# A change to a kernel

A Trainium2 kernel in raw Bass. Each change is traced through the code before it is run; then its result is given, and at the end why.

## The inputs

From the reference program:

~~~python
kernel_name = 'mk_cond_seq_d2_seqx_r4_4821d2'
~~~

The reference program's inputs, by name, type and shape:

~~~text
x: float32 [8, 512, 256]
cond_256: float32 [8, 64]
L0_cond_norm_w: float32 [256, 64]
L0_cond_up_w: float32 [2048, 256]
L0_cond_down_w: float32 [256, 1024]
L1_cond_attn_gamma_w: float32 [256, 64]
L1_cond_attn_beta_w: float32 [256, 64]
L1_cond_W_q: float32 [256, 256]
L1_cond_W_k: float32 [256, 256]
L1_cond_W_v: float32 [256, 256]
L1_cond_W_o: float32 [256, 256]
L1_cond_attn_alpha_w: float32 [256, 64]
L1_cond_ffn_gamma_w: float32 [256, 64]
L1_cond_ffn_beta_w: float32 [256, 64]
L1_cond_gate_w: float32 [1024, 256]
L1_cond_hidden_w: float32 [1024, 256]
L1_cond_out_w: float32 [256, 1024]
L1_cond_out_b: float32 [256]
L1_cond_ffn_alpha_w: float32 [256, 64]
~~~

## The kernel

This version passes the check below. Parts that the changes do not touch are left out, as marked.

~~~python
import concourse.bass as bass
from concourse import mybir
from contextlib import ExitStack
def cond_seq_kernel(nc, x_tok, xT, condT, vec_wT, up_wT, down_wT, wqT, wkT, wvT, woT, gate_wT, hidden_wT,
                    out_wT, out_b, out):
    f32 = mybir.dt.float32
    f32r = mybir.dt.float32r
    bf16 = mybir.dt.bfloat16
    ALU = mybir.AluOpType
    ACT = mybir.ActivationFunctionType
    AX = mybir.AxisListType
    P = 128
    B = condT.shape[1]
    C = condT.shape[0]
    D = vec_wT.shape[2]
    KD = D // P
    S = xT.shape[0] * P // B
# ... lines 18 to 20 left out
    NH = gate_wT.shape[1] // P
    HD = 16
    G = 4
    J = 4
    GP = G // 2
# ... lines 26 to 29 left out
    PARTS = ((0, 0), (0, 1), (1, 0))
    ROWS = 3 * HD
    SROWS = ROWS + 2
    ctx = ExitStack()
    with ctx:
        def sb(stack, name, shape, dt=f32, side="left"):
            return stack.enter_context(nc.sbuf_tensor(name, shape, dt, side=side))
        def sem(name):
            return ctx.enter_context(nc.semaphore(name))
# ... lines 39 to 43 left out
        single = [ctx.enter_context(nc.psum_tensor(f"bank{i}", [P, W], f32)) for i in range(6)]
        raw_pair = ctx.enter_context(nc.psum_tensor("raw_pair", [P, 2, W], f32))
        psum = [s[:] for s in single] + [raw_pair[:, half, :] for half in range(2)]
# ... lines 47 to 51 left out
        gate_w = [sb(ctx, f"gate_w{i}", [P, KD, NH * P], f32r) for i in range(2)]
        hidden_w = [sb(ctx, f"hidden_w{i}", [P, KD, NH * P], f32r) for i in range(2)]
        out_w = [sb(ctx, f"out_w{i}", [P, NH, D], f32r) for i in range(2)]
# ... lines 55 to 76 left out
        rowmax = sb(ctx, "rowmax", [P, J * T])
        shift = sb(ctx, "shift", [P, 2 * J * T], f32r)
        shift_rows = sb(ctx, "shift_rows", [P, 2 * J * T])
# ... lines 80 to 84 left out
        out_st = up_st[:, 1, :].rearrange("p (k n) -> p k n", k=NH)
# ... lines 86 to 106 left out
        late = [(q_st, wq, wqT), (k_st, wk, wkT), (v_st, wv, wvT), (o_st, wo, woT),
                (hidden_st, hidden_w, hidden_wT), (out_st, out_w, out_wT), (gate_st, gate_w, gate_wT)]
        WO = 3
        CHUNKS = [slice(FF, FF + W), slice(0, W), slice(FF + W, FF + 2 * W), slice(W, 2 * W)]
# ... lines 111 to 149 left out
        pair_full = [sem("bank_a_full"), sem("bank_b_full")]
        pair_free = [sem("bank_a_free"), sem("bank_b_free")]
        q_in_high = sem("q_in_high")
        q_in_low = sem("q_in_low")
        f_in_high = sem("f_in_high")
        f_in_copied = sem("f_in_copied")
        f_in_low = sem("f_in_low")
        qk_high = sem("qk_high")
        stacked = [sem(f"stacked{m}") for m in range(2)]
        raw_full = sem("raw_full")
        raw_read = sem("raw_read")
        raw_one_full = sem("raw_one_full")
        raw_one_read = sem("raw_one_read")
        shift_high = sem("shift_high")
        shift_low = sem("shift_low")
        shift_turned = sem("shift_turned")
        shift_loaded = sem("shift_loaded")
        score_full = sem("score_full")
        exp_done = sem("exp_done")
        pv_done = sem("pv_done")
        o_read = sem("o_read")
        norm_steps = sem("norm_steps")
        on_done = sem("on_done")
        on_high = sem("on_high")
        on_low = sem("on_low")
        x2_done = [sem(f"x2_done{m}") for m in range(2)]
        square3_done = sem("square3_done")
# ... lines 177 to 183 left out
        prod_low = sem("prod_low")
# ... lines 185 to 194 left out
        CREDIT2 = {pair_free[0]: 1, pair_free[1]: 1, raw_read: 1, exp_done: 1, pv_done: 2, o_read: 1, on_low: 1,
                   shift_loaded: 1, prod_low: 1, q_in_low: 1, f_in_low: 2,
                   x2_done[0]: 1, x2_done[1]: 1, y_done: 2, y_stored[0]: 1, y_stored[1]: 1}
        def credited(s, value):
            return value + CREDIT1.get(s, CREDIT2.get(s, 0))
# ... lines 200 to 223 left out
        gate_bank = psum[0:2]
        val_bank = psum[2:4]
        down_bank = psum[5]
        xn_bank = psum[4]
# ... lines 228 to 350 left out
        def pe_tile(pe, n):
            def up(j, part, bank, col, free, full):
# ... lines 353 to 356 left out
                steps = [(a, w, k) for k in range(KD) for a, w in PARTS]
                for i, (a, w, k) in enumerate(steps):
                    last = nc.tensor.matmul(bank[j][:], xs_part[a][:, m % 2, k, :],
                                            up_w[w][:, k, col + j * W:col + (j + 1) * W],
                                            start=(i == 0), stop=(i == len(steps) - 1))
# ... lines 362 to 383 left out
        def dve_tile(dve, n):
# ... lines 385 to 392 left out
            def gate(j):
# ... lines 394 to 401 left out
            if live(n, UP):
                gate(0)
# ... lines 404 to 446 left out
        def load_late_sp(sp, numbers):
            for n in numbers:
                dst, _, src = late[n]
# ... lines 450 to 470 left out
        def late_high_act(act, i):
            n, part = PIECES[i]
            src, dst, _ = late[n]
            act.wait_ge(weight_loaded[n], 2 * J * 16 if n == WO else 16)
            nc.scalar.activation(piece(dst[0], part), piece(src, part), ACT.Copy).then_inc(high_done, 1)
        def late_low_pool(pool, i):
            n, part = PIECES[i]
            src, dst, _ = late[n]
# ... lines 479 to 484 left out
        def xf_of(c):
            return (xa_part, xf_part)[(c + 1) % 2]
# ... lines 487 to 502 left out
        def constants_pool(pool):
            for s, value in list(CREDIT1.items()) + list(CREDIT2.items()):
# ... lines 505 to 511 left out
        def vector_pe(v, k):
            return nc.tensor.matmul(psum[7][:, (v * KD + k) * B:(v * KD + k + 1) * B],
# ... lines 514 to 519 left out
        def vectors_pe(pe):
# ... lines 521 to 526 left out
            for v in range(2):
                last = nc.tensor.matmul(psum[6][0:B, v * D:(v + 1) * D], cond_sb[:], vec_w[:, 5 + v, :],
                                        start=True, stop=True)
            last.then_inc(vectors_done, 1)
        def mean_pe(pe):
            pe.wait_ge(consts_ready, 4)
            pe.wait_ge(down_steps, 1)
            nc.tensor.matmul(psum[5][:, 0:1], ones[:], absum[:], start=True, stop=True).then_inc(mean_summed, 1)
        def vectors_view():
            return psum[7][:, 0:5 * KD * B].rearrange("p (v b) -> p b v", b=B)
# ... lines 537 to 544 left out
        def alphas_dve(dve):
            dve.wait_ge(vectors_done, 3)
            dve.wait_ge(small_loaded, 16 * 2)
            nc.vector.tensor_copy(alpha_sb[:, 0:2, :], psum[6][0:B, :].rearrange("b (a n) -> b a n", a=2)) \
# ... lines 549 to 561 left out
        def down_mean_dve(dve):
            dve.wait_ge(mean_summed, 1)
            nc.vector.tensor_scalar(mean[:], psum[5][:, 0:1], 1.0 / (FF * D), 1e-5, ALU.mult, ALU.max) \
# ... lines 565 to 578 left out
        def phase1_program(eng, tile_step, before):
            for n in range(STEPS):
                before(eng, n)
# ... lines 582 to 587 left out
        HALF_BANK = (psum[3], psum[2])
# ... lines 589 to 592 left out
        def before_sp(sp, n):
            if n == 0:
                load_up_sp(sp, (0,))
            elif n == 1:
                load_up_sp(sp, (1, 2, 3))
            elif n == 2:
                load_down_sp(sp)
                load_late_sp(sp, (0, 1, 2, 3))
            elif n == 3:
                sp.wait_ge(up_low, len(CHUNKS))
                load_late_sp(sp, (4, 5))
            elif n == T + 2:
                sp.wait_ge(down_steps, 6)
                load_late_sp(sp, (6,))
            elif n == 2 * T:
                store_alphas_sp(sp)
            elif n == XA_AT:
# ... lines 610 to 612 left out
            elif n == XA_NEXT_AT:
# ... lines 614 to 617 left out
            elif n >= B * T:
                shift_part_sp(sp, 0, 0, n - B * T)
            elif 0 <= n - STACK_AT < 4:
                sp.wait_ge(stack_ones, 2)
                for w, half, r in STACK_SP[2 * (n - STACK_AT):2 * (n - STACK_AT) + 2]:
                    sp.wait_ge(pair_free[w], credited(pair_free[w], 1))
                    stack_dma(sp, 0, 0, w, half, r)
        def before_act(act, n):
# ... lines 626 to 628 left out
            elif n == 1:
# ... lines 630 to 637 left out
            for w in range(2):
                if n == QK_AT[w] + 1:
                    act.wait_ge(alpha_stored, 16)
                    qk_act(act, 0, w, 0, psum[6 + w])
# ... lines 642 to 656 left out
        def before_pe(pe, n):
            if n == 0:
                scale_pe(pe)
            for w in range(2):
                if n == QK_AT[w]:
                    pe.wait_ge(par_ready, 2)
                    pe.wait_ge(alpha_done, 3)
                    qk_pe(pe, 0, 0, w, 0, psum[6 + w])
# ... lines 665 to 667 left out
        def drain_fill_pe(pe):
            for i in range(DRAIN_FILL):
                nc.tensor.matmul(psum[0][:], wo[0][:, i % GP, 0:P], wo[1][:, 0:2, :].rearrange("p g n -> p (g n)"),
                                 start=(i == 0), stop=(i == DRAIN_FILL - 1))
        def before_dve(dve, n):
# ... lines 673 to 675 left out
            elif n == 1:
                for i in range(1, len(CHUNKS)):
                    up_low_dve(dve, i)
            elif n == STORE:
                vectors_dve(dve)
                alphas_dve(dve)
            for w in range(2):
                if n == QK_AT[w] + 1:
                    qk_dve(dve, 0, w, 0, psum[6 + w])
# ... lines 685 to 690 left out
        hid = [sb(ctx, f"hid{i}", [P, NH, S], f32r) for i in range(2)]
        v_ext = sb(ctx, "v_ext", [P, T, G * J, HD + 1])
        probs = sb(ctx, "probs", [P, 2 * J, S])
# ... lines 694 to 697 left out
        x2 = sb(ctx, "x2", [P, T, D])
        o_sb = sb(ctx, "o_sb", [P, S])
        o_tok = sb(ctx, "o_tok", [P, S])
        o_pair = sb(ctx, "o_pair", [P, S])
        inv_sum = sb(ctx, "inv_sum", [P, S // 32, 1])
        ss3 = sb(ctx, "ss3", [P, T])
        ms3 = sb(ctx, "ms3", [P, T])
# ... lines 705 to 712 stand in the diff
        RAWS = 2 * T
        AHEAD = RAWS + 3
        HALVES = 2 * G * T
        SHIFTS = 8 * 16
        STACK = 12 * 16
        RESERVED = NH - 2
        def staging(m, w, early=False):
            if m == 0 or early:
                return split[:, 2 + w, :], split[:, 6 + w, :]
            return hid[0][:, RESERVED + w, :], hid[1][:, RESERVED + w, :]
        PROJECTION = [(a, m, k) for k in range(KD) for a, m in PARTS]
        def qk_pe(pe, c, m, w, use, bank=None):
            bank = ab[w] if bank is None else bank
            pe.wait_ge(q_in_low, credited(q_in_low, c + 1))
            pe.wait_ge(pair_free[w], credited(pair_free[w], use))
            weight = (wq, wk)[w]
            for i, (a, wp, k) in enumerate(PROJECTION):
                last = nc.tensor.matmul(bank[:], weight[wp][:, k, m * P:(m + 1) * P], xa_of(c)[a][:, k, :],
                                        start=(i == 0), stop=(i == 5))
            last.then_inc(pair_full[w], 1)
        def qk_act(act, m, w, use, bank=None, early=False):
            bank = ab[w] if bank is None else bank
            act.wait_ge(pair_full[w], use + 1)
            nc.scalar.activation(staging(m, w, early)[0], bank[:], ACT.Copy, scale=SOFTMAX_SCALE if w == 0 else 1.0) \
                .then_inc(qk_high, 1)
        def qk_dve(dve, m, w, n, bank=None, early=False):
            bank = ab[w] if bank is None else bank
            dve.wait_ge(qk_high, n + w + 1)
            high, low = staging(m, w, early)
            nc.vector.scalar_tensor_tensor(low, bank[:], SOFTMAX_SCALE if w == 0 else 1.0, high.bitcast(f32),
                                           ALU.mult, ALU.subtract).then_inc(pair_free[w], 1)
        def stacks_of(b, m):
            if (b, m) == (1, 0):
                return hid[0][:, 2:2 + G, :], hid[1][:, 2:2 + G, :]
            return q_stack[:, G * m:G * (m + 1), :], k_stack[:, G * m:G * (m + 1), :]
        def stack_dma(eng, c, m, w, half, r, early=False):
# ... lines 749 to 752 left out
        def stack_sp(sp, c, m, uses, scores=None, all_rows=False, early=False):
            for w in range(2):
                sp.wait_ge(pair_free[w], credited(pair_free[w], uses[w] + 1))
                if scores is not None:
# ... lines 757 to 760 left out
        def stack_act(act, c, m, half, use, scores=None):
            act.wait_ge(pair_free[1], credited(pair_free[1], use + 1))
            if scores is not None:
# ... lines 764 to 766 left out
        def v_pe(pe, c, m, use):
            pe.wait_ge(q_in_low, credited(q_in_low, c + 1))
            pe.wait_ge(pair_free[m], credited(pair_free[m], use))
            for t in range(HALF):
                tok = (m * HALF + t) * P
                for i, (a, wp, k) in enumerate(PROJECTION):
                    last = nc.tensor.matmul(ab[m][:, t * D:(t + 1) * D], xa_of(c)[a][:, k, tok:tok + P],
                                            wv[wp][:, k, :], start=(i == 0), stop=(i == 5))
            last.then_inc(pair_full[m], 1)
        def v_act(act, c, m, use):
            act.wait_ge(pv_done, credited(pv_done, c * 16))
            act.wait_ge(pair_full[m], use + 1)
            nc.scalar.activation(v_ext[:, m * HALF:(m + 1) * HALF, :, 0:HD],
                                 ab[m][:].rearrange("p (t h d) -> p t h d", t=HALF, d=HD), ACT.Copy) \
                .then_inc(pair_free[m], 1)
        AHEAD_FIRST = AHEAD + 1
        LAST_PAUSE = 5
        def raw_of(b, h, ffn):
# ... lines 785 to 789 left out
            return raw_at(b, h + AHEAD_FIRST) if h < HALVES - (AHEAD_FIRST - AHEAD) else None
        def raw_at(b, n):
            return b + n // (RAWS * G), n % (RAWS * G) // RAWS, n % RAWS
        def raw_pe(pe, b, g, e, half):
            slot, qt = 2 * (g % 2) + e // T, e % T
            q_rows, k_rows = stacks_of(b, g // 2)
# ... lines 796 to 799 left out
            rows = slice(64 * half, 64 * half + ROWS)
            mm = nc.tensor.matmul(raw_pair[:, half, :], q_rows[rows, slot, qt * P:(qt + 1) * P],
                                  k_rows[rows, slot, :], start=True, stop=True)
            if half == 0:
                mm.then_inc(raw_full, 1)
        def raw_half_pe(pe, b, g, e, half, n):
            slot, qt = 2 * (g % 2) + e // T, e % T
            q_rows, k_rows = stacks_of(b, g // 2)
            before = b * (RAWS * G) + RAWS * g + e
# ... lines 809 to 812 left out
            else:
                pe.wait_ge(raw_read, credited(raw_read, before))
            rows = slice(64 * half, 64 * half + ROWS)
            nc.tensor.matmul(raw_pair[:, half, :], q_rows[rows, slot, qt * P:(qt + 1) * P],
                             k_rows[rows, slot, :], start=True, stop=True) \
# ... lines 818 to 826 left out
        def shift_dve(dve, b, g):
            n = J * T
# ... lines 829 to 836 left out
        def shift_dma(eng, b, g, part, i):
            row = ROWS + part
            dst = stacks_of(b, g // 2)[0][row:row + 65:64, 2 * (g % 2):2 * (g % 2) + 2, :].rearrange("h s (q i r) -> h s q i r", q=T, r=32)
            first = 32 * i + J * T * part
            eng.dma_start(dst[:, :, :, i, :].bitcast(f32), shift_rows[first:first + J * T, :]) \
# ... lines 842 to 849 left out
                for i in range((P // 32, second)[part]):
                    shift_dma(sp, b, g, part, i)
        def shift_act(act, b, g):
            act.wait_ge(shift_turned, b * G + (g + 1))
            for i in range(P // 64, P // 32):
                shift_dma(act, b, g, 1, i)
        def score_pe(pe, b, g, kt, j):
# ... lines 857 to 874 stand in the diff
                pe.wait_ge(pair_free[m], credited(pair_free[m], v_use[m] + 1))
            pe.wait_ge(exp_done, credited(exp_done, b * 64 + (16 * g + J * (kt + 1))))
            if kt == 0:
                pe.wait_ge(o_read, credited(o_read, b * G + g))
            for j in range(J):
                last = nc.tensor.matmul(o_bank[32 * j:32 * j + HD + 1, :], v_ext[:, kt, J * g + j, :],
                                        probs[:, (kt % 2) * J + j, :], start=(kt == 0), stop=(kt == T - 1))
# ... lines 882 to 903 left out
        def normalise_act(act, b, gp, wo_use=None):
            act.wait_ge(on_done, b * GP + (gp + 1))
            if wo_use is not None:
                act.wait_ge(pair_free[1], credited(pair_free[1], wo_use + 1))
# ... lines 908 to 912 left out
        def bank_view(m):
            return ab[m][:].rearrange("p (t n) -> p t n", t=HALF)
        def halves(tile, m):
            return tile[:, m * HALF:(m + 1) * HALF, :]
        def by_tiles(tile):
            return tile[:].rearrange("p (t n) -> p t n", t=HALF)
        def wo_pe(pe, c, t, use):
            m = t // HALF
            if t == 0:
                pe.wait_ge(on_low, credited(on_low, c * GP + GP))
            if t % HALF == 0:
                pe.wait_ge(pair_free[m], credited(pair_free[m], use))
            steps = [(a, wp, gp) for gp in range(GP) for a, wp in PARTS]
            for i, (a, wp, gp) in enumerate(steps):
                last = nc.tensor.matmul(ab[m][:, (t % HALF) * D:(t % HALF + 1) * D],
                                        split[:, 4 * a + gp, t * P:(t + 1) * P], wo[wp][:, gp, :],
                                        start=(i == 0), stop=(i == len(steps) - 1))
            if t % HALF == HALF - 1:
                last.then_inc(pair_full[m], 1)
        def wo_dve(dve, c, m, use):
            dve.wait_ge(aalpha_loaded, (c + 1) * 16)
            dve.wait_ge(pair_full[m], use + 1)
            dve.wait_ge(y_done, credited(y_done, 2 * c - 1 + m))
            nc.vector.tensor_tensor(by_tiles(scratch[m]), bank_view(m),
                                    aalpha[:].unsqueeze(1).broadcast_to([P, HALF, D]), ALU.mult) \
                .then_inc(pair_free[m], 1)
        def x2_dve(dve, c, m, use, rows=None):
            dve.wait_ge(x1_loaded, (c + 1) * 16)
            if rows is None:
                dve.wait_ge(y_stored[m], credited(y_stored[m], c * 16))
            dve.wait_ge(pair_free[m], credited(pair_free[m], use + 1))
            nc.vector.tensor_tensor(halves(rows or x2, m), halves(x1_in, m), by_tiles(scratch[m]), ALU.add) \
                .then_inc(x2_done[m], 1)
        def squares_act(act, c, m, rows=None, junk=None):
            act.wait_ge(x2_done[m], credited(x2_done[m], c + 1))
            for t in range(m * HALF, (m + 1) * HALF):
                last = nc.scalar.activation((junk or scratch[m])[:, (t % HALF) * D:(t % HALF + 1) * D], (rows or x2)[:, t, :],
# ... lines 950 to 958 left out
        def scaled_wo_pool(pool, step):
            halves_of = [x_in[:, 2 * n:2 * n + 2, :, :].rearrange("p t k n -> p t (k n)") for n in range(2)]
            scale = aalpha[:].unsqueeze(1).broadcast_to([P, GP, D])
            if step < 2:
                pool.wait_ge(aalpha_loaded, B * 16)
                nc.gpsimd.tensor_tensor(halves_of[step], wo[step][:].bitcast(f32), scale, ALU.mult) \
                    .then_inc(alpha_product, 1)
            elif step == 2:
# ... lines 967 to 980 left out
        def normed_dve(dve, c, rows=None, normed=None):
            dve.wait_ge(rstd3_done, c + 1)
            for t in range(HALF):
                last = nc.vector.tensor_scalar((normed or normed_rows)(t), (rows or x2)[:, t, :], rstd3[:, t:t + 1], None, ALU.mult)
            last.then_inc(xn3_done, 1)
        def normed_act(act, c, rows=None, normed=None):
            act.wait_ge(rstd3_done, c + 1)
            for t in range(HALF, T):
                last = nc.scalar.activation((normed or normed_rows)(t), (rows or x2)[:, t, :], ACT.Copy,
                                            scale=rstd3[:, t:t + 1])
            last.then_inc(xn3_done, 1)
        def bias_pool(pool, c, rows=None):
            pool.wait_ge(fbias_loaded, (c + 1) * 16)
            pool.wait_ge(xn3_done, 2 * c + 2)
            rows = rows or x2
            nc.gpsimd.tensor_tensor(rows[:], rows[:], fbias[:].unsqueeze(1).broadcast_to([P, T, D]), ALU.add) \
                .then_inc(x2_biased, 1)
        def xf_pe(pe, c, use, normed=None):
            pe.wait_ge(xn3_done, 2 * c + 2)
            for k in (0, 1) if normed else (1, 0):
                pe.wait_ge(pair_free[k], credited(pair_free[k], use[k]))
                for t in range(T):
                    last = nc.tensor.transpose(ab[k][:, t * P:(t + 1) * P], (normed or normed_rows)(t)[:, k * P:(k + 1) * P],
                                               ident[:])
                last.then_inc(pair_full[k], 1)
        def affine_dve(dve, c):
            nc.vector.tensor_copy(affine[:], par[:, c, FGAM:FGAM + 2 * KD]).then_inc(affine_ready, 1)
        def xf_dve(dve, c, use):
            dve.wait_ge(pair_free[1], credited(pair_free[1], use[1] + 1))
            nc.vector.tensor_copy(xf_of(c)[0][:, 1, :].rearrange("p (t n) -> p t n", t=T), x_in[:, :, 1, :]) \
                .then_inc(f_in_copied, 1)
        def affine_rows_act(act, c, k):
            nc.scalar.activation(x_in[:, :, k, :], ab[k][:].rearrange("p (t n) -> p t n", t=T), ACT.Identity,
                                 bias=affine[:, KD + k:KD + k + 1], scale=affine[:, k:k + 1]).then_inc(pair_free[k], 1)
        def rounded_rows_act(act, c, k):
            nc.scalar.activation(xf_of(c)[0][:, k, :], ab[k][:], ACT.Identity,
                                 bias=affine[:, KD + k:KD + k + 1], scale=affine[:, k:k + 1]) \
                .then_inc((f_in_high, f_in_copied)[k], 1)
        def xf_act(act, c, use, splits):
            act.wait_ge(affine_ready, c + 1)
            act.wait_ge(q_in_low, credited(q_in_low, splits))
            act.wait_ge(pair_full[1], use[1] + 1)
            affine_rows_act(act, c, 1)
            act.wait_ge(pair_full[0], use[0] + 1)
            rounded_rows_act(act, c, 0)
            affine_rows_act(act, c, 0)
        def last_xf_act(act, c, use):
            act.wait_ge(affine_ready, c + 1)
            act.wait_ge(q_in_low, credited(q_in_low, B))
            act.wait_ge(pair_full[0], use[0] + 1)
            rounded_rows_act(act, c, 0)
            affine_rows_act(act, c, 0)
        def xf_pool(pool, c, use, order):
            for k in order:
                pool.wait_ge(pair_free[k], credited(pair_free[k], use[k] + 1))
                if k == 1:
                    pool.wait_ge(f_in_copied, c + 1)
                nc.gpsimd.tensor_tensor(xf_of(c)[1][:, k, :].rearrange("p (t n) -> p t n", t=T), x_in[:, :, k, :],
# ... lines 1039 to 1045 stand in the diff
            pe.wait_ge(f_in_copied, c + 1)
            pe.wait_ge(pair_free[n], credited(pair_free[n], use + (max(f - 1, 0) if spare else f)))
            weight = (gate_w, hidden_w)[n]
            for i, (a, wp, k) in enumerate([(a, wp, k) for a, wp in PARTS for k in order]):
                if n == 0 and f == 0 and a == 1:
                    pe.wait_ge(f_in_low, credited(f_in_low, KD * c + (order.index(k) + 1)))
                last = nc.tensor.matmul(work_bank(n, f, spare)[:], weight[wp][:, k, f * P:(f + 1) * P], xf_of(c)[a][:, k, :],
                                        start=(i == 0), stop=(i == 5))
            last.then_inc(pair_full[n], 1)
        def gate_act(act, c, f, use, spare=False):
            act.wait_ge(pair_full[0], use + (f + 1))
            if f > 0:
                act.wait_ge(pair_free[1], credited(pair_free[1], use + f))
            nc.scalar.activation(scratch[0][:], work_bank(0, f, spare)[:], ACT.Tanh, scale=0.5).then_inc(tanh_done, 1)
        def gate_dve(dve, c, f, spare=False):
            dve.wait_ge(tanh_done, c * NH + (f + 1))
            nc.vector.scalar_tensor_tensor(scratch[0][:], scratch[0][:], 1.0, work_bank(0, f, spare)[:], ALU.add, ALU.mult) \
                .then_inc(pair_free[0], 1)
        def product_dve(dve, c, f, use, spare=False):
            dve.wait_ge(pair_free[0], credited(pair_free[0], use + (f + 1)))
            dve.wait_ge(prod_low, credited(prod_low, c * NH + f))
            dve.wait_ge(pair_full[1], use + (f + 1))
            nc.vector.scalar_tensor_tensor(scratch[1][:], scratch[0][:], 0.5, work_bank(1, f, spare)[:], ALU.mult, ALU.mult) \
                .then_inc(pair_free[1], 1)
        def product_act(act, c, f, use, staged):
            if f == RESERVED:
                act.wait_ge(stacked[1], staged * STACK)
            act.wait_ge(pair_free[1], credited(pair_free[1], use + (f + 1)))
            nc.scalar.activation(hid[0][:, f, :], scratch[1][:], ACT.Copy).then_inc(prod_high, 1)
        def product_pool(pool, c, f):
            pool.wait_ge(prod_high, c * NH + (f + 1))
            nc.gpsimd.tensor_tensor(hid[1][:, f, :], scratch[1][:], hid[0][:, f, :].bitcast(f32), ALU.subtract) \
# ... lines 1078 to 1085 stand in the diff
            for i in range(half * n, half * n + n):
                a, wp, f = steps[i]
                last = nc.tensor.matmul(ab[m][:, (t % HALF) * D:(t % HALF + 1) * D], hid[a][:, f, t * P:(t + 1) * P],
# ... lines 1089 to 1094 stand in the diff
            dve.wait_ge(pair_full[m], use + 1)
            nc.vector.tensor_tensor(by_tiles(scratch[m]), bank_view(m),
                                    fscale[:].unsqueeze(1).broadcast_to([P, HALF, D]), ALU.mult).then_inc(pair_free[m], 1)
        def out_pool(pool, c, m, use):
            pool.wait_ge(x2_biased, c + 1)
            pool.wait_ge(pair_free[m], credited(pair_free[m], use + 1))
# ... lines 1101 to 1107 stand in the diff
        def plan(ffn, following):
            table = [[] for _ in range(HALVES)]
            if ffn:
                table[0] = [("qk", 1, 0), ("qk", 1, 1)]
                for m in range(2):
                    table[V_AT[m]] = [("v", m)]
            else:
                table[0] = [("v", 0)]
                table[3] = [("v", 1)]
            if following:
                for w in range(2):
                    table[(QK0_AT if ffn else QK0_FIRST)[w]] = [("qk", 0, w)]
            if ffn:
                table[WO_AT] = [("wo", 0), ("wo", 1)]
                table[WO_AT + 1] = [("wo", 2), ("wo", 3)]
                table[XF_AT] = [("xf",)]
                for f in range(NH):
# ... lines 1125 to 1136 stand in the diff
                orders = ["qk1", "v", "wo"] + qk0 + ["xf"], ["qk1", "wo", "v", "xf"] + qk0
            else:
                orders = ["v"] + qk0, ["v"] + qk0
            at = {stage: tuple(order.index(stage) for order in orders) for stage in orders[0]}
            n = len(orders[0])
            at["hidden"] = n
            at["out"] = n + NH
            return at, (n + NH + 1 if ffn else n)
# ... lines 1145 to 1150 left out
        def fill_behind_pe(pe, u, at):
            pe.wait_ge(pair_free[1], credited(pair_free[1], u + at["xf"][1] + 1))
            for i in range(FILL):
                nc.tensor.matmul(ab[1][:], wo[0][:, i % GP, 0:P], wo[1][:, 0:2, :].rearrange("p g n -> p (g n)"),
                                 start=(i == 0), stop=(i == FILL - 1))
        def fill_last_pe(pe, h, u, at):
            if h == LAST_FILLS[0]:
                pe.wait_ge(pair_free[0], credited(pair_free[0], u + at["wo"][0] + 1))
            for i in range(LAST_FILL):
                nc.tensor.matmul(ab[0][:], wo[0][:, i % GP, 0:P], wo[1][:, 0:2, :].rearrange("p g n -> p (g n)"),
                                 start=(i == 0), stop=(i == LAST_FILL - 1))
        def fill_pe(pe, h, u, at, count):
            if h == FILL_NEXT:
                pe.wait_ge(pair_free[0], credited(pair_free[0], u + at["qk0"][0] + 1))
            for i in range(count):
                nc.tensor.matmul(ab[0][:], wo[0][:, i % GP, 0:P], wo[1][:, 0:2, :].rearrange("p g n -> p (g n)"),
# ... lines 1167 to 1171 left out
        def excursion_pe(pe, b, h, ffn, following):
            g, kt = h // 2 // T, h // 2 % T
            raws = raw_of(b, h, ffn) is not None
            if raws:
                rb, rg, e = raw_of(b, h, ffn)
            for x in range(2):
                score_pe(pe, b, g, kt, 2 * (h % 2) + x)
                if raws and ffn:
# ... lines 1180 to 1185 stand in the diff
                if not ffn and h == 1:
                    pe.wait_ge(pair_free[1], credited(pair_free[1], 2))
                excursion_pe(pe, b, h, ffn, following)
                if not ffn and h == 2:
                    turn_pe(pe, B * T - 1)
                if not ffn and h == 3:
                    pe.wait_ge(xa_done, credited(xa_done, B * T))
                n = h // 2
                if h % 2 == 0 and (n > 0 or ffn):
                    pb, pg = last_of(b, n // T) if n % T == 0 else (b, n // T)
                    values_pe(pe, pb, pg, (n - 1) % T, both(u, at["v"]) if n in (1, 1 + HALF) else None)
                if not ffn and not table[h] and (h % 2 == 1 and h > 1 or h in LONG_FILLS):
                    fill_pe(pe, h, u, at, LONG_FILLS.get(h, FILL))
                if not following and h == XF_AT + 1:
                    fill_behind_pe(pe, u, at)
                if not following and h in LAST_FILLS:
                    fill_last_pe(pe, h, u, at)
                for p in table[h]:
                    if p[0] == "qk":
                        qk_pe(pe, b if p[1] == 1 else b + 1, p[1], p[2], u + at[f"qk{p[1]}"][p[2]])
                    elif p[0] == "v":
                        v_pe(pe, b, p[1], u + at["v"][p[1]])
                    elif p[0] == "wo":
# ... lines 1209 to 1223 stand in the diff
                    elif p[0] == "qk" and p[1:] != (1, 0):
                        if not ffn and p[2] == 0:
                            act.wait_ge(stacked[1], STACK)
                        qk_act(act, p[1], p[2], u + at[f"qk{p[1]}"][p[2]])
                if ffn and h == V_AT[1] + 1:
                    v_act(act, b, 1, u + at["v"][1])
                for x in range(2):
                    exp_act(act, b, g, kt, 2 * (h % 2) + x)
                if not following and h in (14, 22):
                    shift_act(act, b, h // 8 + 1)
                for p in done:
                    if p[0] == "hidden":
                        product_act(act, b - 1, p[1], u + at["hidden"], b + 1)
                        if not following and p[1] == 3:
# ... lines 1238 to 1251 left out
                if following > 1 and h == SPLIT_NEXT:
# ... lines 1253 to 1258 left out
                if ffn and h == WO_AT + 3:
                    normed_act(act, b - 1)
                if ffn and h == XF_AT:
                    xf_act(act, b - 1, both(u, at["xf"]), b + 2 if following else b + 1)
                if ffn and following and h in (TO_STACK, TO_STACK + 1):
                    stack_act(act, b + 1, 0, h - TO_STACK, u + at["qk0"][1], b * 64 + 32)
        def dve_batch(dve, b, u, ffn, following):
# ... lines 1266 to 1272 stand in the diff
                    elif ffn and p == ("qk", 0, 0):
                        qk_dve(dve, 0, 0, 4 * b + 4)
                    elif p[0] == "wo" and p[1] % HALF == HALF - 1:
                        wo_dve(dve, b - 1, p[1] // HALF, u + at["wo"][p[1] // HALF])
                        if p[1] == T - 1:
                            x2_dve(dve, b - 1, 1, u + at["wo"][1])
                    elif p[0] == "hidden":
                        product_dve(dve, b - 1, p[1], u + at["hidden"])
                    elif p[0] == "out" and p[1] % HALF == HALF - 1 and p[2] == 1:
                        out_dve(dve, b - 1, p[1] // HALF, u + at["out"])
# ... lines 1283 to 1287 left out
                if h < HALVES and raw_of(b, h, ffn) is not None:
# ... lines 1289 to 1303 left out
                for p in done:
                    if p[0] == "gate":
                        gate_dve(dve, b - 1, p[1])
                    elif p == ("qk", 1, 1):
                        qk_dve(dve, 1, 1, 4 * b + 2)
                    elif not ffn and p == ("qk", 0, 0):
                        qk_dve(dve, 0, 0, 4 * b + 4)
                if h < HALVES and h % 8 == 0 and (g > 0 or ffn):
# ... lines 1312 to 1316 left out
                if h == 0 and ffn:
                    turn_dve(dve, b - 1, GP - 1)
                if h % 8 == 1 and g > 0:
                    divide_dve(dve, b, g - 1)
                if h % 8 == 2 and g == 2:
                    turn_dve(dve, b, 0)
        def pool_batch(pool, b, u, ffn, following):
# ... lines 1324 to 1330 stand in the diff
                    normalise_pool(pool, b, 0)
                if following > 1 and h == SPLIT_NEXT:
                    split_xa_pool(pool, b + 2)
                if ffn and h == WO_AT + 3:
                    rstd_pool(pool, b - 1)
                if ffn and h == XF_AT:
                    xf_pool(pool, b - 1, both(u, at["xf"]), (1, 0))
                    bias_pool(pool, b - 1)
                for p in done:
                    if p[0] == "hidden":
                        product_pool(pool, b - 1, p[1])
                        if not following and p[1] < 4:
                            scaled_wo_pool(pool, p[1])
                    elif p[0] == "out" and p[1] % HALF == HALF - 1 and p[2] == 1:
                        out_pool(pool, b - 1, p[1] // HALF, u + at["out"])
# ... lines 1346 to 1353 left out
        def sp_store(sp, c):
            for m in range(2):
                sp.wait_ge(y_done, credited(y_done, 2 * c + (m + 1)))
                sp.dma_start(out[c, m * HALF * P:(m + 1) * HALF * P, :].rearrange("(t p) n -> p t n", p=P),
                             halves(x2, m)).then_inc(y_stored[m], 16)
        def sp_batch(sp, b, u, ffn, following):
            at = uses(ffn, following)[0]
# ... lines 1361 to 1366 left out
            if ffn:
                sp.wait_ge(f_in_low, credited(f_in_low, b * KD))
# ... lines 1369 to 1371 left out
            if following > 1:
# ... lines 1373 to 1377 left out
            if ffn:
                shift_sp(sp, b, 2, P // 32 if following else P // 64)
            if ffn and following:
# ... lines 1381 to 1383 left out
            shift_sp(sp, b, 3, P // 32 if following else P // 64)
            if following:
# ... lines 1386 to 1390 left out
        LAST_BANKS = (psum[2], psum[5], psum[6], psum[7])
# ... lines 1392 to 1408 left out
        def act_before(act):
# ... lines 1410 to 1415 left out
            nc.scalar.activation(exp_junk[:], minus_half[:, 0:1], ACT.Exp)
# ... lines 1417 to 1421 left out
        def act_after(act):
# ... lines 1423 to 1427 left out
            for f in range(NH):
# ... lines 1429 to 1439 left out
        def pool_after(pool):
# ... lines 1441 to 1444 left out
            for f in range(NH):
# ... lines 1446 to 1459 left out
        LAST_WO_BANKS = (psum[6], psum[7], psum[3], psum[1])
        def last_wo_pe(pe, gp, part):
            for t in range(T):
                a, wp = part
                last = nc.tensor.matmul(LAST_WO_BANKS[t][:, 0:D], split[:, 4 * a + gp, t * P:(t + 1) * P], wo[wp][:, gp, :],
                                        start=(gp == 0 and part == PARTS[0]), stop=(gp == GP - 1 and part == PARTS[-1]))
                if gp == GP - 1 and part == PARTS[-1]:
                    last.then_inc(last_wo_full, 1)
        def last_x2_dve(dve, t):
# ... lines 1469 to 1472 left out
            if t % HALF == HALF - 1:
                last.then_inc(x2_done[t // HALF], 1)
        def fill_last(pe, count):
            for i in range(count):
                nc.tensor.matmul(psum[2][:], wo[0][:, i % GP, 0:P], wo[1][:].rearrange("p g n -> p (g n)"),
                                 start=(i == 0), stop=(i == count - 1))
        def last_out_pe(pe, t, half):
            pe.wait_ge(prod_low, credited(prod_low, (B - 1) * NH + NH // 2 * (half + 1)))
            steps = [(a, wp, f) for f in range(NH) for a, wp in PARTS]
            n = len(steps) // 2
            for i in range(half * n, half * n + n):
                a, wp, f = steps[i]
                last = nc.tensor.matmul(LAST_BANKS[t][:, 0:D], hid[a][:, f, t * P:(t + 1) * P], out_w[wp][:, f, :],
                                        start=(i == 0), stop=(i == len(steps) - 1))
            if half == 1:
                last.then_inc(out_full, 1)
        def first_hidden_pe(pe, c):
            pe.wait_ge(f_in_high, c + 1)
            pe.wait_ge(f_in_copied, c + 1)
            for parts in (PARTS[:2], PARTS[2:]):
                if parts == PARTS[2:]:
                    pe.wait_ge(f_in_low, credited(f_in_low, KD * (c + 1)))
                for n, weight in enumerate((gate_w, hidden_w)):
                    for i, (a, wp, k) in enumerate([(a, wp, k) for a, wp in parts for k in range(KD)]):
                        last = nc.tensor.matmul(work_bank(n, 0, True)[:], weight[wp][:, k, 0:P], xf_of(c)[a][:, k, :],
                                                start=(parts == PARTS[:2] and i == 0),
                                                stop=(parts == PARTS[2:] and i == KD - 1))
                    if parts == PARTS[2:]:
                        last.then_inc(pair_full[n], 1)
        def pe_after(pe):
            values_pe(pe, B - 1, G - 1, T - 1)
            pe.wait_ge(raw_read, credited(raw_read, B * RAWS * G))
            pe.wait_ge(pair_free[0], credited(pair_free[0], END))
            pe.wait_ge(scaled_low, 1)
            pe.wait_ge(on_low, credited(on_low, (B - 1) * GP + 1))
            for part in PARTS:
# ... lines 1509 to 1513 left out
            for part in PARTS[:2]:
                last_wo_pe(pe, GP - 1, part)
            pe.wait_ge(on_low, credited(on_low, B * GP))
            last_wo_pe(pe, GP - 1, PARTS[2])
# ... lines 1518 to 1523 left out
            for f in range(1, NH):
                for n in range(2):
                    hidden_pe(pe, B - 1, n, f, END + 1, True)
# ... lines 1527 to 1553 left out
        def last_xf_dve(dve):
            c = B - 1
            dve.wait_ge(affine_ready, c + 1)
            dve.wait_ge(pair_full[1], END + 1)
            scale, bias = affine[:, 1:2], affine[:, KD + 1:KD + 2]
            nc.vector.tensor_scalar(xf_of(c)[0][:, 1, :], ab[1][:], scale, bias, ALU.mult, ALU.add) \
                .then_inc(f_in_copied, 1)
            nc.vector.tensor_scalar(x_in[:, :, 1, :], ab[1][:].rearrange("p (t n) -> p t n", t=T), scale, bias,
                                    ALU.mult, ALU.add).then_inc(pair_free[1], 1)
            dve.wait_ge(pair_free[0], credited(pair_free[0], END + 1))
            nc.vector.tensor_tensor(xf_of(c)[1][:, 0, :].rearrange("p (t n) -> p t n", t=T), x_in[:, :, 0, :],
                                    xf_of(c)[0][:, 0, :].rearrange("p (t n) -> p t n", t=T).bitcast(f32),
                                    ALU.subtract).then_inc(f_in_low, 1)
# ... lines 1567 to 1587 left out
        with nc.Block() as block:
            @block.sync
            def _(sp):
                phase2_program(sp, sp_before, sp_batch, sp_after)
            @block.scalar
            def _(act):
                phase2_program(act, act_before, act_batch, act_after)
            @block.gpsimd
            def _(pool):
                phase2_program(pool, pool_before, pool_batch, pool_after)
            @block.tensor
            def _(pe):
                phase2_program(pe, pe_before, pe_batch, pe_after)
            @block.vector
            def _(dve):
# ... lines 1603 to 1634 left out
~~~

## The check

Each version is built for the chip and then run in the instruction-level simulator with its race detector on. The run must end, and the outputs must be finite and agree with the reference within bounds. A version can fail by a data race, a semaphore race, a deadlock, NaN or inf, wrong values, a read of memory that it has not written, or a refusal by the build. The simulator fills memory that was never written with NaN and refuses most reads of bytes that still belong to an earlier tile. The race detector takes semaphore waits and drains, with what follows from them, as order. Queue order serves between TensorE's matmuls and transposes, except in the row-tile case below; on another engine it does not order a compute instruction's write after an earlier compute instruction's read, whatever the distance. It also counts as data races, when nothing orders them, two engines on one PSUM bank and 32-partition quadrant, reads included; two matmuls from different row tiles of one tiling mode into one bank and quadrant; and two Pool instructions in which different Q7 cores both read or both write the same 16 partitions, the cores being counted from each operand's start partition. A wait on an engine's compute instruction covers its earlier compute instructions. Most reads of SBUF or PSUM bytes last written under another tensor's name are refused, padding included.

## Change 1, to the kernel above

~~~diff
--- before.py
+++ after.py
@@ -705,8 +705,9 @@
         affine = sb(ctx, "affine", [P, 2 * KD])
         rstd3 = sb(ctx, "rstd3", [P, T])
         scratch = [sb(ctx, f"scratch{i}", [P, W]) for i in range(2)]
-        score_bank = psum[0:3]
+        score_bank = psum[0:2]
         ab = psum[3:5]
+        turn_bank = (psum[2], psum[3], psum[4])
         o_bank = psum[5]
         SOFTMAX_SCALE = HD ** -0.5
         HALF = T // 2
@@ -857,18 +858,18 @@
             half, slot = j % 2, 2 * (g % 2) + j // 2
             q_rows, k_rows = stacks_of(b, g // 2)
             c = 16 * g + J * kt + j
-            pe.wait_ge(exp_done, credited(exp_done, b * 64 + (c - 2 if c >= 3 else 0)))
+            pe.wait_ge(exp_done, credited(exp_done, max(b * 64 + c - 1, 0)))
             if kt == 0 and j == 0:
                 pe.wait_ge(shift_loaded, credited(shift_loaded, (b * G + (g + 1)) * SHIFTS))
             rows = slice(64 * half, 64 * half + SROWS)
-            nc.tensor.matmul(score_bank[c % 3][:], k_rows[rows, slot, kt * P:(kt + 1) * P], q_rows[rows, slot, :],
+            nc.tensor.matmul(score_bank[c % 2][:], k_rows[rows, slot, kt * P:(kt + 1) * P], q_rows[rows, slot, :],
                              start=True, stop=True).then_inc(score_full, 1)
         def exp_act(act, b, g, kt, j):
             if j == 0:
                 act.wait_ge(pv_done, credited(pv_done, b * 16 + (4 * g + kt - 1)))
             c = 16 * g + J * kt + j
             act.wait_ge(score_full, b * 64 + (c + 1))
-            nc.scalar.activation(probs[:, (kt % 2) * J + j, :], score_bank[c % 3][:], ACT.Exp).then_inc(exp_done, 1)
+            nc.scalar.activation(probs[:, (kt % 2) * J + j, :], score_bank[c % 2][:], ACT.Exp).then_inc(exp_done, 1)
         def values_pe(pe, b, g, kt, v_use=None):
             if v_use is not None:
                 m = kt // HALF
@@ -1039,7 +1040,37 @@
                                         xf_of(c)[0][:, k, :].rearrange("p (t n) -> p t n", t=T).bitcast(f32),
                                         ALU.subtract).then_inc(f_in_low, 1)
         def work_bank(n, f, spare):
-            return psum[n] if spare and f % 2 == 0 else ab[n]
+            if spare:
+                return psum[n] if f % 2 == 0 else ab[n]
+            return turn_bank[(2 * f + n) % 3]
+        LOWER, UPPER = slice(0, 64), slice(64, 128)
+        def hidden_free_pe(pe, c, n, f, use):
+            if n == 0 and f > 1:
+                pe.wait_ge(pair_free[1], credited(pair_free[1], use + f - 1))
+            elif n == 0 and f == 1:
+                pe.wait_ge(pair_free[1], credited(pair_free[1], use))
+            elif n == 1:
+                pe.wait_ge(pair_free[0], credited(pair_free[0], use + f))
+        def hidden_lower_pe(pe, c, n, f, use):
+            hidden_free_pe(pe, c, n, f, use)
+            if n == 0 and f == 0:
+                pe.wait_ge(f_in_high, c + 1)
+                pe.wait_ge(f_in_copied, c + 1)
+            weight = (gate_w, hidden_w)[n]
+            for i, (a, wp, k) in enumerate([(a, wp, k) for a, wp in PARTS for k in (1, 0)]):
+                if n == 0 and f == 0 and a == 1:
+                    pe.wait_ge(f_in_low, credited(f_in_low, KD * c + (2 - k)))
+                nc.tensor.matmul(work_bank(n, f, False)[:], weight[wp][LOWER, k, f * P:(f + 1) * P],
+                                 xf_of(c)[a][LOWER, k, :], start=(i == 0), stop=False)
+                yield
+        def hidden_upper_pe(pe, c, n, f, use):
+            weight = (gate_w, hidden_w)[n]
+            for i, (a, wp, k) in enumerate([(a, wp, k) for a, wp in PARTS for k in (1, 0)]):
+                last = nc.tensor.matmul(work_bank(n, f, False)[:], weight[wp][UPPER, k, f * P:(f + 1) * P],
+                                        xf_of(c)[a][UPPER, k, :], start=False, stop=(i == 5))
+                if i == 5:
+                    last.then_inc(pair_full[n], 1)
+                yield
         def hidden_pe(pe, c, n, f, use, spare=False):
             order = (0, 1) if spare else (1, 0)
             pe.wait_ge(f_in_high, c + 1)
@@ -1078,8 +1109,7 @@
                 .then_inc(prod_low, 1)
         def out_pe(pe, c, t, half, use):
             m = t // HALF
-            if half == 0 and t % HALF == 0:
-                pe.wait_ge(pair_free[m], credited(pair_free[m], use))
+            out_free_pe(pe, t, half, use - NH)
             pe.wait_ge(prod_low, credited(prod_low, c * NH + NH // 2 * (half + 1)))
             steps = [(a, wp, f) for f in range(NH) for a, wp in PARTS]
             n = len(steps) // 2
@@ -1089,6 +1119,42 @@
                                         out_w[wp][:, f, :], start=(i == 0), stop=(i == len(steps) - 1))
             if t % HALF == HALF - 1 and half == 1:
                 last.then_inc(pair_full[m], 1)
+        def out_steps(half):
+            steps = [(a, wp, f) for f in range(NH) for a, wp in PARTS]
+            n = len(steps) // 2
+            return list(enumerate(steps))[half * n:half * n + n]
+        def out_half_pe(c, t, i, step, rows):
+            a, wp, f = step
+            return nc.tensor.matmul(ab[t // HALF][:, (t % HALF) * D:(t % HALF + 1) * D],
+                                    hid[a][rows, f, t * P:(t + 1) * P], out_w[wp][rows, f, :],
+                                    start=(rows == LOWER and i == 0), stop=(rows == UPPER and i == len(PARTS) * NH - 1))
+        def out_free_pe(pe, t, half, hidden_use):
+            if half == 0 and t == 0:
+                pe.wait_ge(pair_free[1], credited(pair_free[1], hidden_use + NH - 1))
+            elif half == 0 and t == HALF:
+                pe.wait_ge(pair_free[0], credited(pair_free[0], hidden_use + NH))
+        def out_lower_pe(pe, c, t, half, hidden_use):
+            out_free_pe(pe, t, half, hidden_use)
+            pe.wait_ge(prod_low, credited(prod_low, c * NH + NH // 2 * (half + 1)))
+            for n, (i, step) in enumerate(out_steps(half)):
+                out_half_pe(c, t, i, step, LOWER)
+                if n % 2 == 1:
+                    yield
+        def out_upper_pe(pe, c, t, half):
+            for n, (i, step) in enumerate(out_steps(half)):
+                last = out_half_pe(c, t, i, step, UPPER)
+                if half == 1 and t % HALF == HALF - 1 and n == len(out_steps(half)) - 1:
+                    last.then_inc(pair_full[t // HALF], 1)
+                if n % 2 == 1:
+                    yield
+        def beside_pe(lower, upper):
+            for _ in range(6):
+                for half in (lower, upper):
+                    if half is not None:
+                        next(half)
+            for half in (lower, upper):
+                if half is not None:
+                    next(half, None)
         def out_dve(dve, c, m, use):
             dve.wait_ge(fscale_loaded, (c + 1) * 16)
             dve.wait_ge(prod_low, credited(prod_low, c * NH + NH))
@@ -1101,7 +1167,7 @@
             nc.gpsimd.tensor_tensor(halves(x2, m), halves(x2, m), by_tiles(scratch[m]), ALU.add).then_inc(y_done, 1)
         WO_AT = 2
         QK0_FIRST, QK0_AT, V_AT, TO_STACK = (5, 7), (5, 7), (1, 4), 16
-        OUT_PIECES = ([(0, 0)], [(2, 0)], [(0, 1)], [(1, 0)], [(1, 1)], [(2, 1)], [(3, 0)], [(3, 1)])
+        OUT_PIECES = ((0, 0), (2, 0), (0, 1), (2, 1), (1, 0), (3, 0), (1, 1), (3, 1))
         LAST_PIECES = ((0, 0), (0, 1), (1, 0), (1, 1), (2, 0), (2, 1), (3, 0), (3, 1))
         LAST_OUT_AT = (25, 27, 29, 31)
         XF_AT, FFN_AT, OUT_AT, SPLIT_NEXT = 6, 8, 24, 25
@@ -1125,12 +1191,17 @@
                     table[FFN_AT + 2 * f] = [("gate", f)]
                     table[FFN_AT + 2 * f + 1] = [("hidden", f)]
                 if following:
-                    for n, pieces in enumerate(OUT_PIECES):
-                        table[OUT_AT + n] = [("out", t, half) for t, half in pieces]
+                    for n, (t, half) in enumerate(OUT_PIECES):
+                        table[OUT_AT + n] = [("out", t, half)]
                 else:
                     for h, (t, half) in zip(LAST_OUT_AT, LAST_PIECES):
                         table[h] = [("out", t, half)]
             return table
+        def finished(table, following, h):
+            before = table[h - 1] if h > 0 else []
+            skewed = ("gate", "hidden", "out") if following else ("gate", "hidden")
+            done = [p for p in (table[h - 2] if h > 1 else []) if p[0] in skewed]
+            return done + [p for p in before if p[0] not in skewed or h == HALVES]
         def uses(ffn, following):
             qk0 = ["qk0"] * (following > 0)
             if ffn:
@@ -1180,6 +1251,14 @@
                     raw_pe(pe, rb, rg, e, 1 - x)
                 elif raws:
                     raw_half_pe(pe, rb, rg, e, 1 - x, h)
+        def lower_pe(pe, b, p, u, at):
+            if p[0] == "out":
+                return out_lower_pe(pe, b - 1, p[1], p[2], u + at["hidden"])
+            return hidden_lower_pe(pe, b - 1, 0 if p[0] == "gate" else 1, p[1], u + at["hidden"])
+        def upper_pe(pe, b, p, u, at):
+            if p[0] == "out":
+                return out_upper_pe(pe, b - 1, p[1], p[2])
+            return hidden_upper_pe(pe, b - 1, 0 if p[0] == "gate" else 1, p[1], u + at["hidden"])
         def pe_batch(pe, b, u, ffn, following):
             table, at = plan(ffn, following), uses(ffn, following)[0]
             for h in range(HALVES):
@@ -1209,15 +1288,18 @@
                         wo_pe(pe, b - 1, p[1], u + at["wo"][p[1] // HALF])
                     elif p[0] == "xf":
                         xf_pe(pe, b - 1, both(u, at["xf"]))
-                    elif p[0] == "out":
+                    elif p[0] == "out" and not following:
                         out_pe(pe, b - 1, p[1], p[2], u + at["out"])
                     else:
-                        hidden_pe(pe, b - 1, 0 if p[0] == "gate" else 1, p[1], u + at["hidden"])
+                        lower = lower_pe(pe, b, p, u, at)
+                        beside_pe(lower, None if h == FFN_AT else upper_pe(pe, b, table[h - 1][0], u, at))
+                if ffn and h == (HALVES - 1 if following else OUT_AT):
+                    beside_pe(None, upper_pe(pe, b, table[h if following else h - 1][0], u, at))
         def act_batch(act, b, u, ffn, following):
             table, at = plan(ffn, following), uses(ffn, following)[0]
             for h in range(HALVES):
                 g, kt = h // 2 // T, h // 2 % T
-                done = table[h - 1] if h > 0 else []
+                done = finished(table, following, h)
                 for p in done:
                     if p[0] == "gate":
                         gate_act(act, b - 1, p[1], u + at["hidden"])
@@ -1266,7 +1348,7 @@
             table, at = plan(ffn, following), uses(ffn, following)[0]
             for h in range(HALVES + 1):
                 g = h // 2 // T
-                done = table[h - 1] if h > 0 else []
+                done = finished(table, following, h)
                 for p in done:
                     if p == ("qk", 0, 1):
                         qk_dve(dve, 0, 1, 4 * b + 4)
@@ -1324,7 +1406,7 @@
             table, at = plan(ffn, following), uses(ffn, following)[0]
             for h in range(HALVES + 1):
                 g = h // 2 // T
-                done = table[h - 1] if h > 0 else []
+                done = finished(table, following, h)
                 if ffn and h == 1:
                     normalise_pool(pool, b - 1, GP - 1)
                 if g == 2 and h % 8 == 4:
~~~

### Trace

1. The hunks, in order.
- `score_bank` shrinks to `psum[0:2]`; new `turn_bank = (psum[2], psum[3], psum[4])`, overlapping `ab = psum[3:5]`.
- `score_pe`/`exp_act`: bank `c % 2`; the `exp_done` wait becomes `max(b*64 + c - 1, 0)`.
- `work_bank` without `spare` returns `turn_bank[(2f+n) % 3]`; new `hidden_free_pe`, `hidden_lower_pe` (rows 0:64) and `hidden_upper_pe` (rows 64:128).
- `out_pe` waits through `out_free_pe`; new `out_half_pe`, `out_lower_pe`, `out_upper_pe`, `beside_pe`.
- `OUT_PIECES` reordered; `finished` delays the consumers of gate, hidden (and out when following) by one more step.
- `pe_batch` issues lower of step h beside upper of step h-1, plus one trailing upper.
- `act_batch`, `dve_batch`, `pool_batch` use `finished`.

2. Sizes. `stop=(i == 5)` with three `PARTS` gives KD = 2, D = 256. `b * 64` scores = 16·G, with `c = 16g + J·kt + j`, gives T = 4, HALF = 2, HALVES = 32. FFN_AT = 8 and OUT_AT = 24 give NH = 8. Batch 0 has no ffn, so the new code first runs at b = 1, h = 8.

3. Score banks. `exp_done` has credit 1, but `credited` adds it to the value, so the wait means that many real increments. Score c reuses the bank of score c-2, whose exp is increment number b·64 + c - 1.
- c = 0, b = 0: wait 0, nothing to protect in phase 2.
- c = 2: wait 1, exp 0 done.
- c = 63: wait 62, exp 61 done.
- b = 1, c = 0: wait 63, exp 62 of batch 0 done, bank 0.
The count matches the reuse distance. Can it deadlock? `exp_act` for c-2 needs `score_full` c-1, issued earlier on PE, so not by itself. The entry from phase 1 into `psum[0:2]` is in left-out lines.

4. Bank rotation. (f, n) → index (2f+n) % 3: gate0 psum[2], hidden0 psum[3], gate1 psum[4], hidden1 psum[2], gate2 psum[3], and at the end gate7 (14 % 3 = 2) psum[4], hidden7 (15 % 3 = 0) psum[2].
- hidden1 reuses gate0's bank and waits `pair_free[0] >= use + 1`, the increment of `gate_dve(0)`, which follows `tanh_done`. Both readers are covered.
- gate2 reuses hidden0's bank and waits `pair_free[1] >= use + 1`, from `product_dve(0)`.
- gate1 on ab[1] waits `pair_free[1] >= use`; hidden0 on ab[0] waits `pair_free[0] >= use`. These cover the xf reads.
- gate0 on psum[2] has no free wait. Its previous user is hidden7 of the earlier batch, read by `product_dve(7)`, and PE has since waited on later `pair_free[1]` counts in `qk_pe` and `xf_pe`.
The write-after-read side closes on these lines.

5. Issue order on PE. `beside_pe` alternates `next(lower)` and `next(upper)` six times.
- h = 8: upper is None. Six matmuls on rows 0:64 go into psum[2], `start=(i == 0)`, `stop=False`, and none carries `then_inc`.
- h = 9: lower hidden0 (rows 0:64, psum[3]) alternates with upper gate0 (rows 64:128, psum[2]).
- h = 10: lower gate1 (psum[4]) beside upper hidden0 (psum[3]).
Within one step the two halves are in different banks. Each operand starts at partition 0 or 64 for both `weight` and `xf_of`, so the tile position is legal, and the output spans all 128 partitions, 512 columns.

6. Lower and upper of the same group. Gate0's lower matmuls (row tile 0:64) and upper matmuls (row tile 64:128) both write the whole of psum[2], all four quadrants. Both are 64-row tiles with all 128 output partitions, so one tiling mode. The Trainium skill, page "PSUM — Partial Sum Buffer", says different row tiles cannot use one bank at the same time and software must synchronise them; the check states that queue order does not serve across row tiles. So is there a semaphore chain from the last lower matmul (h = 8) to the first upper matmul (h = 9)?

A wait on a PE instruction covers earlier PE instructions, so a chain needs a PE increment issued after lower gate0, then a wait on it or its consequence before upper gate0. PE instructions between the two, besides the first lower matmul of hidden0, which carries no `then_inc`:
- `excursion_pe` at h = 9: `score_pe` for c = 18 and 19 (g = 1, kt = 0, j = 2, 3; c = 2h + x), each incrementing `score_full`, and `raw_pe`.
- h odd, so no `values_pe`; fills apply only to `not ffn` or other steps.
- `hidden_free_pe(n=1, f=0)`.

Waits in that stretch:
- score c = 18 waits `exp_done >= b·64 + 17`: exp of c = 16, whose score was issued at h = 8 before lower gate0.
- score c = 19 waits `b·64 + 18`: exp of c = 17, also issued in the excursion of h = 8, ahead of the table work.
- `pair_free[0] >= use`: the xf increment from ACT at h = 6, depending on PE work of h = 6.
None of these follows a PE instruction issued after lower gate0.

7. The raw path. With ffn, `raw_pe` at x = 0 issues half 1 and at x = 1 half 0, which carries `raw_full`. The waits of `raw_pe` are left out. By the printed increments, the only `raw_full` increment after lower gate0 is on the last matmul of the h = 9 excursion; a wait placed ahead of a raw matmul at h = 9 can only depend on the `raw_full` of h = 8, issued before lower gate0. `hidden_upper_pe` itself contains no wait. On the printed lines, the upper matmuls into psum[2] are unordered against the lower ones.

8. Even steps. At h = 10, upper hidden0 follows lower hidden0 of h = 9. `values_pe` at n = 5 waits `exp_done` for kt = 0 of g = 1, value b·64 + 16 + 4 = 20, exp of c = 19, scored in the h = 9 excursion before lower hidden0. `hidden_free_pe(0, 1)` waits on the xf count. Again no cover. The pattern repeats to h = 24, where upper hidden7 runs.

9. Out pieces, when following. Order t = 0, 2, 0, 2, 1, 3, 1, 3 alternates ab[0] and ab[1]. At h = 26, lower (0,1) writes ab[0] after upper (0,0) wrote it at h = 25, and the same reasoning applies; at h = 31, the trailing upper (3,1) follows lower (3,1) into ab[1] with no instruction between them at all. For values: `start` of (1,0) at h = 28 clears ab[0]'s bits after upper (0,1) at h = 27; (3,0) at h = 29 starts after upper (2,1) at h = 28. The sums hold. `out_free_pe` at t = 0 waits `product_dve(6)`, reader of hidden6 (13 % 3 = 1, psum[3]); at t = 2 it waits `gate_dve(7)`, reader of psum[4]. Both match.

10. Deadlock check. `gate_act(0)` moves to h = 10 and needs `pair_full[0]` from upper gate0 at h = 9; lower hidden1 at h = 11 needs `gate_dve(0)` at h = 10. Scores at h = 10 need exps of h = 9 only. No cycle appears. `finished` at h = 32 returns table[30] and table[31], so the last out consumers still run.

11. Weighing. Counts, reuse waits and accumulation flags check out, and the operands look legal. The first fault met is the pair of row tiles writing psum[2] at b = 1, h = 8 and 9 with no semaphore order, present on every schedule and repeated for each group; the back-to-back pair at h = 31 is the plainest case when a batch has both ffn and following. A build refusal is a distant second. The forecast is a data race on a PSUM bank.

Verdict before the run: it fails with a data race (chance of passing: 12 in 100).

### Result

The version failed with a data race.

~~~text
PsumBankConflict: PSUM bank conflict (core 0): PE WRITE(bank2) and the earlier PE WRITE(bank2) both use PSUM bank 2, partitions 0-31, and nothing orders them: the earlier instruction is PE instruction #1553 and engine PE is only synchronized with PE instructions through #1543. PSUM collision: two Tensor Engine matmuls from different row tiles (stationary operands at SBUF partitions 0 and 64, tiling mode 64x128) write the same PSUM bank quadrant (partitions 0-127 and 0-127) without ordering. The PE array runs different row tiles of one tiling mode concurrently; on trn2 this is NRT error 1004 (PSUM_COLLISION) at 4 or more fp32 columns per matmul and silently wrong sums at 1-2 columns.
Prior Instruction I-6468 :  PE Matmult wait:S[f_in_low]>=4 out=[dt.float32@bank2_set:[[512, 128], [1, 512]]] in=[dt.float32r@xf_part1_set:[[1024, 64], [1, 512]], dt.float32r@gate_w0_set:[[2048, 64], [1, 128]]] start_tensor_calc=False stop_tensor_calc=False tile_size=(64, 128) tile_position=(0, 0) 
Current Instruction I-6478 :  PE Matmult out=[dt.float32@bank2_set:[[512, 128], [1, 512]]] in=[dt.float32r@xf_part0_set+66048:[[1024, 64], [1, 512]], dt.float32r@gate_w0_set+132096:[[2048, 64], [1, 128]]] start_tensor_calc=False stop_tensor_calc=False tile_size=(64, 128) tile_position=(64, 0) 
~~~

## Trying a fix

Steps 6 and 7 found this fault: I-6468 is a matmul of `hidden_lower_pe`, I-6478 of `hidden_upper_pe`, both for gate 0 into `psum[2]`. A repair must order every reused bank between steps, step 9's upper-to-lower reuse and the trailing upper included, while each pair stays unwaited.

~~~diff
--- before.py
+++ after.py
@@ -1045,4 +1045,5 @@
             return turn_bank[(2 * f + n) % 3]
         LOWER, UPPER = slice(0, 64), slice(64, 128)
+        lower_done = sem("lower_done")
         def hidden_free_pe(pe, c, n, f, use):
             if n == 0 and f > 1:
@@ -1061,6 +1062,8 @@
                 if n == 0 and f == 0 and a == 1:
                     pe.wait_ge(f_in_low, credited(f_in_low, KD * c + (2 - k)))
-                nc.tensor.matmul(work_bank(n, f, False)[:], weight[wp][LOWER, k, f * P:(f + 1) * P],
-                                 xf_of(c)[a][LOWER, k, :], start=(i == 0), stop=False)
+                last = nc.tensor.matmul(work_bank(n, f, False)[:], weight[wp][LOWER, k, f * P:(f + 1) * P],
+                                        xf_of(c)[a][LOWER, k, :], start=(i == 0), stop=False)
+                if i == 5:
+                    last.then_inc(lower_done, 1)
                 yield
         def hidden_upper_pe(pe, c, n, f, use):
@@ -1138,5 +1141,7 @@
             pe.wait_ge(prod_low, credited(prod_low, c * NH + NH // 2 * (half + 1)))
             for n, (i, step) in enumerate(out_steps(half)):
-                out_half_pe(c, t, i, step, LOWER)
+                last = out_half_pe(c, t, i, step, LOWER)
+                if n == len(out_steps(half)) - 1:
+                    last.then_inc(lower_done, 1)
                 if n % 2 == 1:
                     yield
@@ -1148,10 +1153,12 @@
                 if n % 2 == 1:
                     yield
-        def beside_pe(lower, upper):
+        def beside_pe(pe, lower, upper, steps_done):
+            if upper is not None:
+                pe.wait_ge(lower_done, steps_done)
             for _ in range(6):
-                for half in (lower, upper):
+                for half in (upper, lower):
                     if half is not None:
                         next(half)
-            for half in (lower, upper):
+            for half in (upper, lower):
                 if half is not None:
                     next(half, None)
@@ -1293,7 +1300,9 @@
                     else:
                         lower = lower_pe(pe, b, p, u, at)
-                        beside_pe(lower, None if h == FFN_AT else upper_pe(pe, b, table[h - 1][0], u, at))
+                        beside_pe(pe, lower, None if h == FFN_AT else upper_pe(pe, b, table[h - 1][0], u, at),
+                                  (b - 1) * (HALVES - FFN_AT) + h - FFN_AT)
                 if ffn and h == (HALVES - 1 if following else OUT_AT):
-                    beside_pe(None, upper_pe(pe, b, table[h if following else h - 1][0], u, at))
+                    beside_pe(pe, None, upper_pe(pe, b, table[h if following else h - 1][0], u, at),
+                              (b - 1) * (HALVES - FFN_AT) + (h + 1 if following else h) - FFN_AT)
         def act_batch(act, b, u, ffn, following):
             table, at = plan(ffn, following), uses(ffn, following)[0]
~~~

With the upper half issued first, the last lower matmul ends each pair, so waiting on its count covers both halves of the step before. Counts run 24 per following batch: 1 at h = 9, 24 for the trailing upper, and 16 for the last batch's. PE waits only on its own earlier matmuls, so no cycle forms. The main risk is left-out code, such as the split at `SPLIT_NEXT`, meeting the delayed hidden reads, or a first use of `psum[2]` left unordered. Chance of passing: 72 in 100.

The patched version passed the check.

The run confirms that the patched version passes every check of the simulator; it was not run on a chip. The patch cures the fault with real completion order between steps and keeps each pair side by side. It gives up overlap between one step's row-tile matmuls and the next step's, and swaps the order within a pair.

## Why change 1 failed

Different row tiles of one tiling mode may not write one PSUM bank at the same time, and queue order does not keep them apart; the check states this, and so does the Trainium skill, page "PSUM — Partial Sum Buffer". Before the change `hidden_pe` and `out_pe` used all 128 rows, where queue order serves. On a chip, overlap of two such writes at 512 columns raises error 1004 (not run).

The trace in hindsight. Steps 6 and 7 decided it, and they hold. Step 9 is false where it puts no instruction between lower (3,1) and the trailing upper (3,1) at h = 31, and so is the back-to-back pair of step 11: in the failing version `beside_pe` ends each round with the upper half, so the last two matmuls of upper (1,1) into `ab[0]` stand between them. They carry no wait, so the pair is still unordered.

Step 8 calls the wait of `hidden_free_pe(0, 1)` the xf count. With a following batch, `uses` puts qk0 last on `ab[1]`, so it is the qk0 count, from PE work of h = 7, which gives no cover either.

Step 4 names hidden7 of the earlier batch as the previous user of `psum[2]`; that does not hold at b = 1, since batch 0 has no ffn. Step 7 rested on the left-out waits of `raw_pe`; the message settles that doubt, as the order it reports ends before the lower matmul.

Step 3 left the entry from phase 1 into `psum[0:2]` to left-out lines; the patched version keeps the two score banks and their wait unchanged, and passes. The first run stopped before it reached step 9's out pieces in `ab[0]` and `ab[1]`. The patched version orders them in both directions with `lower_done` alone: the upper half goes first in each pair, so a wait on the last lower matmul covers both halves.

To carry over. When a change lets different row tiles of one tiling mode write one PSUM bank and quadrant, as when it splits a matmul's contraction, look for an increment on the last matmul of one row tile or on a later TensorE matmul or transpose, and a PE wait on it, direct or through another engine, or for an explicit drain, before the first matmul of the other, in both directions of reuse. Issuing them a step apart on the TensorE queue does not order them.
